# A change to a kernel

A Trainium2 kernel in raw Bass. Each change is traced through the code before it is run; then its result is given, and at the end why.

## The inputs

From the reference program:

~~~python
kernel_name = 'mk_flamingo_gated_d2_seqx_r4_1937d4'
~~~

The reference program's inputs, by name, type and shape:

~~~text
x: float32 [16, 256, 256]
ctx_1024: float32 [16, 77, 256]
mask_1x1xSxS2_fk0: float32 [1, 1, 256, 77]
mask_BxS2_bf0: bool [16, 77]
g_xattn: float32 [2]
g_ffn: float32 [2]
L0_xattn_Wq: float32 [256, 256]
L0_xattn_bq: float32 [256]
L0_xattn_Wk: float32 [256, 256]
L0_xattn_bk: float32 [256]
L0_xattn_Wv: float32 [256, 256]
L0_xattn_bv: float32 [256]
L0_xattn_Wp: float32 [256, 256]
L0_xattn_bp: float32 [256]
L0_ffn_gate_w: float32 [8, 256]
L0_ffn_w1: float32 [8, 256, 256]
L0_ffn_b1: float32 [8, 256]
L0_ffn_w2: float32 [8, 256, 256]
L0_ffn_b2: float32 [8, 256]
L0_ffn_w3: float32 [8, 256, 256]
L0_ffn_b3: float32 [8, 256]
L0_ffn_sw1: float32 [256, 256]
L0_ffn_sb1: float32 [256]
L0_ffn_sw2: float32 [256, 256]
L0_ffn_sb2: float32 [256]
L0_ffn_sw3: float32 [256, 256]
L0_ffn_sb3: float32 [256]
L1_xattn_Wq: float32 [256, 256]
L1_xattn_bq: float32 [256]
L1_xattn_Wk: float32 [256, 256]
L1_xattn_bk: float32 [256]
L1_xattn_Wv: float32 [256, 256]
L1_xattn_bv: float32 [256]
L1_xattn_Wo: float32 [256, 256]
L1_xattn_bo: float32 [256]
L1_xattn_ln1_g: float32 [256]
L1_xattn_ln1_b: float32 [256]
L1_xattn_W1: float32 [256, 1024]
L1_xattn_b1: float32 [1024]
L1_xattn_W2: float32 [1024, 256]
L1_xattn_b2: float32 [256]
L1_xattn_ln2_g: float32 [256]
L1_xattn_ln2_b: float32 [256]
L1_ffn_ln1_g: float32 [256]
L1_ffn_ln1_b: float32 [256]
L1_ffn_w1: float32 [1024, 256]
L1_ffn_b1: float32 [1024]
L1_ffn_ln2_g: float32 [1024]
L1_ffn_ln2_b: float32 [1024]
L1_ffn_w2: float32 [256, 1024]
L1_ffn_b2: float32 [256]
~~~

## The kernel

This version passes the check below. Parts that the changes do not touch are left out, as marked.

~~~python
import numpy as np
from contextlib import ExitStack
import concourse.bass as bass
from concourse import mybir
from concourse.alu_op_type import AluOpType as ALU
F32 = mybir.dt.float32
F32R = mybir.dt.float32r
U8 = mybir.dt.uint8
U32 = mybir.dt.uint32
I32 = mybir.dt.int32
ACT = mybir.ActivationFunctionType
AX = mybir.AxisListType
P = 128
BATCH, SEQ, DIM = 16, 256, 256
# ... lines 15 to 17 left out
HEADS, HD = 16, 16
EXPERTS = 8
KC = DIM // P
TILES = BATCH * SEQ // P
# ... lines 22 to 27 left out
MT = 4
MB = TILES // MT
MN = MT * P
HID = 1024
HC = HID // P
# ... lines 33 to 40 left out
ROUTED = TILES + EXPERTS - 1
SORTED = BT * ROUTED
# ... lines 43 to 53 left out
SHARED = BATCH - LATE
ALL = ROUTED + LATE
HALF = TILES // 2
RINGS = 4
# ... lines 58 to 74 left out
def after(engine, semaphore, value):
    if not (isinstance(value, int) and value <= 0):
        engine.wait_ge(semaphore, value)
class Block:
    def __init__(self, n, parity, half, base=0):
        self.n, self.z, self.half, self.base = n, parity, half, base
        self.count = n + base
    def next(self):
        return Block(self.n + 1, 1 - self.z, self.half + self.z, self.base)
    def last(self):
        return Block(self.n - 1, 1 - self.z, self.half - (1 - self.z), self.base)
def paired_blocks(engine, count, body, base=0, reach=1):
    body(Block(0, 0, 0, base), False, reach)
    with engine.Fori(0, (count - 1 - reach) // 2) as i:
        body(Block(2 * i + 1, 1, i, base), True, reach)
        body(Block(2 * i + 2, 0, i + 1, base), True, reach)
    for n in range(count - reach, count):
        body(Block(n, n % 2, n // 2, base), True, count - 1 - n)
# ... lines 93 to 103 left out
    for w1, w3, w2 in [[i[f"L0_ffn_sw{n}"] for n in (1, 3, 2)]] + [[i[f"L0_ffn_w{n}"][e] for n in (1, 3, 2)] for e in range(EXPERTS)]:
# ... lines 105 to 137 left out
def flamingo_kernel(nc, d, out):
# ... lines 139 to 144 left out
    with root:
        def sb(scope, name, shape, dt=F32):
            return scope.enter_context(nc.sbuf_tensor("s_" + name, shape, dt))
        def sem(name):
            return root.enter_context(nc.semaphore(name))
        x = sb(root, "x", [P, TILES, DIM])
        ident = sb(root, "ident", [P, P])
# ... lines 152 to 157 left out
        gates_raw = sb(root, "gates_raw", [P, 4])
        gates = sb(root, "gates", [P, 4])
        slots = sb(root, "slots", [P, TILES, 2], U32)
        tokens = sb(root, "tokens", [P, SORTED], U32)
# ... lines 162 to 167 stand in the diff
            ap = ones[:, 0:1]
            for _ in shape[2:]:
                ap = ap.unsqueeze(1)
            return ap.broadcast_to(shape)
        class AttentionSignals:
# ... lines 173 to 217 left out
            y_ps = sem("a_y_ps")
# ... lines 219 to 292 left out
        def split_bias(dve, bias, parts, split, count):
            dve.tensor_tensor(bias[:], bias[:], parts[:].bitcast(F32), ALU.subtract).then_inc(split, 1)
            dve.wait_ge(split, count + 1)
            dve.tensor_scalar(bias[:], bias[:], ident[:, 1:2], None, ALU.mult).then_inc(split, 1)
            dve.wait_ge(split, count + 2)
            dve.scalar_tensor_tensor(parts[:], parts[:].bitcast(F32), ident[:, 0:1], bias[:], ALU.mult, ALU.add).then_inc(split, 1)
        def attention_on_vector(dve, a, z_kept, additive_mask, tail=None, late=None):
            def weight_residue(n):
                part, i = WA_SPLIT[n]
                dve.wait_ge(a.w_round, 3 * a.stage + n + 1)
                dve.tensor_tensor(a.w_lo[:, part].rearrange("p k n -> p (k n)"), a.w_raw[:, i],
                                  a.w_hi[:, part].bitcast(F32).rearrange("p k n -> p (k n)"),
                                  ALU.subtract).then_inc(a.w_split, 1)
# ... lines 306 to 328 left out
            def x_residue(b):
                dve.wait_ge(a.x_round, b.count + 1)
                dve.tensor_tensor(a.x_lo[:].rearrange("p k n -> p (k n)"), a.misc,
                                  a.x_hi[:].bitcast(F32).rearrange("p k n -> p (k n)"),
                                  ALU.subtract).then_inc(a.x_split, 1)
# ... lines 334 to 363 left out
            def less_max(b, j):
# ... lines 365 to 368 left out
                dve.tensor_tensor(a.prob[j % 2][:].rearrange("p (c h) n -> p c h n", c=2), s,
                                  mx.unsqueeze(3).broadcast_to([P, 2, HPC // 2, CTXP]),
                                  ALU.subtract).then_inc(a.scores_read, 1)
# ... lines 372 to 380 left out
            def o_residue(b):
                dve.wait_ge(a.o_round, b.count + 1)
                dve.tensor_tensor(a.o_lo[:].rearrange("p k n -> p (k n)"), a.o_t_bank,
                                  a.o_hi[:].bitcast(F32).rearrange("p k n -> p (k n)"),
                                  ALU.subtract).then_inc(a.o_split, 1)
            def residual(b):
                dve.wait_ge(a.y_ps, b.count + 1)
                y = a.misc.rearrange("p (t c) -> p t c", t=BT)
                if a.stage == 0:
                    dve.wait_ge(a.ln_kept, b.count + 1)
                    dve.scalar_tensor_tensor(tiles(b), y, gates[:, 0:1], tiles(b), ALU.mult,
                                             ALU.add).then_inc(a.y_done, 1)
                else:
                    kept = z_kept[:, bass.ds(BT * b.n, BT), :]
                    dve.wait_ge(a.ln_kept, b.count + 1)
                    dve.tensor_tensor(kept, y, kept, ALU.add).then_inc(a.y_done, 1)
# ... lines 397 to 471 left out
            def body(b, behind, ahead):
# ... lines 473 to 521 left out
            final = Block(BATCH - 1, 1, (BATCH - 2) // 2, a.base)
# ... lines 523 to 532 left out
        def attention_on_scalar(act, a, z_kept, ffn_tokens=None, ffn_bias=None, ffn_gelu=None, ffn_rounded=None):
# ... lines 534 to 559 left out
            def exponential(b, j):
# ... lines 561 to 564 left out
                act.activation(tail.rearrange("p (h n) -> p h n", n=TAIL), a.prob[j % 2][:, :, MAIN:], ACT.Exp,
                               scale=HD ** -0.5).then_inc(a.exp_done, 1)
# ... lines 567 to 590 left out
            def body(b, behind, ahead):
# ... lines 592 to 618 left out
            final = Block(BATCH - 1, 1, (BATCH - 2) // 2, a.base)
# ... lines 620 to 636 left out
        def attention_on_tensor(pe, a, last_of_mixture=None, ffn_transpose=None, ffn_up=None):
# ... lines 638 to 665 left out
            def score(b, j):
# ... lines 667 to 673 left out
                for i in range(3):
                    for c in range(2):
                        rows = slice(c * P // 2, (c + 1) * P // 2)
# ... lines 677 to 753 left out
            def body(b, behind, ahead):
# ... lines 755 to 787 left out
            final = Block(BATCH - 1, 1, (BATCH - 2) // 2, a.base)
# ... lines 789 to 801 left out
        def attention_on_gpsimd(pool, a, z_kept, side_job):
# ... lines 803 to 881 left out
            def body(b, behind, ahead):
# ... lines 883 to 1129 left out
        def mixture_on_scalar(act, m, next_loads, next_weights):
            def normed(b):
                act.wait_ge(m.ln_rstd, b.n + 1)
                for t in range(BT):
                    tile = BT * b.n + t
                    last = act.activation(m.xn[:, tile, :], x[:, tile, :], ACT.Identity, bias=m.shift[b.z][:, t:t + 1],
                                          scale=m.rstd[b.z][:, t:t + 1])
# ... lines 1137 to 1167 left out
            def tile_values(g):
                act.wait_ge(m.rows_built, g + 1)
                after(act, m.placed_ps, 2 * (g - RINGS + 1) if g >= RINGS else 0)
                for pair in range(4):
                    for v in range(2):
                        last = act.activation(m.tile_values[g % RINGS][:, pair, v, :], m.tile_hot[g % RINGS][:, pair, :], ACT.Copy,
                                              scale=m.values[:, 2 * g + pair // 2, pair % 2, v:v + 1])
# ... lines 1175 to 1221 left out
            def output(n):
                act.wait_ge(m.y_ps, SHARED + n + 1)
                after(act, m.tile_out[n % 2], 16 * (n // 2))
                for t in range(BT):
                    last = act.activation(m.tile_y[n % 2][:, t, :], m.routed_y_bank[n % 2][:, t], ACT.Copy,
                                          scale=m.tile_weight[:, BT * n + t:BT * n + t + 1])
# ... lines 1228 to 1258 left out
        def mixture_on_vector(dve, m, mask_of_next):
# ... lines 1260 to 1338 left out
            def hot(g):
# ... lines 1340 to 1348 left out
                rows = dve.tensor_tensor(m.row_hot[g % RINGS], m.numbers[:, 0:P].unsqueeze(1).broadcast_to([P, 4, P]),
                                         row.unsqueeze(2).broadcast_to([P, 4, P]), ALU.is_equal)
                if scaled:
                    dve.wait_ge(m.route, count[0])
                    values = m.values[:, 2 * g:2 * (g + 1)].rearrange("p t s v -> p (t s) v")
                    rows = dve.tensor_tensor(m.tile_values[g % RINGS], m.tile_hot[g % RINGS].unsqueeze(2).broadcast_to([P, 4, 2, SORTED]),
# ... lines 1355 to 1379 left out
            def add(b):
                dve.wait_ge(m.y_ps, b.n + 1)
                xb = tiles(b)
# ... lines 1383 to 1491 left out
            def late_add(n):
                dve.wait_ge(m.y_ps, SHARED + n + 1)
                dve.wait_ge(m.y_done, SHARED + n)
                xb = tiles(nth(SHARED + n - ROUTED))
# ... lines 1496 to 1508 left out
        def mixture_on_tensor(pe, m):
# ... lines 1510 to 1556 left out
            def shared_up(b):
# ... lines 1558 to 1566 left out
                last.then_inc(m.up_done, 1)
# ... lines 1568 to 1624 left out
            def up(g, j):
                z = (g.z + j) % 2
                n = GROUP * g.n + j
                pe.wait_ge(m.up_copied, n + 1)
                pe.wait_ge(m.t_split, n + 1)
                after(pe, m.gated, SHARED + n - 1)
                hi, lo = ([m.up_w[z][:, (2 * k + lower) * MOE_CHUNK:(2 * k + lower + 1) * MOE_CHUNK] for k in range(KC)] for lower in range(2))
                for gate in range(2):
                    for o in range(KC):
                        cut = slice(gate * DIM + o * P, gate * DIM + (o + 1) * P)
                        last = product(pe, m.routed_up_ps[z][:, gate, o], [(hi[k][:, cut], lo[k][:, cut], m.x_hi[z][:, k], m.x_lo[z][:, k])
                                                                          for k in range(KC)])
                last.then_inc(m.up_done, 1)
            def down(g, j):
                z = (g.z + j) % 2
                n = GROUP * g.n + j
                w = weights(g, j)
                hi, lo = (part(w, 2 * KC + lower).rearrange("p (k c) -> p k c", k=KC) for lower in range(2))
                pe.wait_ge(m.chosen_done, n + 1)
                pe.wait_ge(m.h_split, SHARED + n + 1)
                pe.wait_ge(m.y_done, SHARED + n - 1)
                for t in range(BT):
                    tile = slice(t * P, (t + 1) * P)
                    product(pe, m.routed_y_bank[z][:, t], [(m.h_hi[z][:, k, tile], m.h_lo[z][:, k, tile], hi[:, k], lo[:, k])
                                                           for k in range(KC)], stop=False)
                    last = pe.matmul(m.routed_y_bank[z][:, t], m.choice[j][:], m.bias_parts[:, 2 * DIM:], start=False, stop=True)
                last.then_inc(m.y_ps, 1)
# ... lines 1652 to 1657 left out
            def late_up(n):
# ... lines 1659 to 1666 left out
                last.then_inc(m.up_done, 1)
            def late_down(n):
                z = n % 2
                pe.wait_ge(m.h_split, SHARED + n + 1)
# ... lines 1671 to 1676 left out
                last.then_inc(m.y_ps, 1)
# ... lines 1678 to 1707 left out
        class FeedForward(ParameterSignals):
            def __init__(self, scope, w_raw):
# ... lines 1710 to 1720 left out
                self.const_done = sem("f_const_done")
                self.y_sum = sem("f_y_sum")
                self.bn2_done = sem("f_bn2_done")
# ... lines 1724 to 1726 left out
                self.ln2_rstd = sem("f_ln2_rstd")
                self.out_scaled = sem("f_out_scaled")
                self.out_ready = sem("f_out_ready")
                self.x_done = sem("f_x_done")
                self.x1_scaled = sem("f_x1_scaled")
                self.up_done = sem("f_up_done")
                self.gelu_done = sem("f_gelu_done")
                self.h_round = sem("f_h_round")
                self.h_split = sem("f_h_split")
                self.y_ps = sem("f_y_ps")
# ... lines 1737 to 1753 left out
        def ffn_on_scalar(act, f, tail_of_attention):
            ternary_first = Block(0, 0, 0, w.base)
            first = Block(0, 0, 0, f.base)
            def tokens_rounded(b):
                act.wait_ge(f.xt_ps, b.count + 1)
                bank = f.first_xt_bank if isinstance(b.n, int) and b.n == 0 else f.xt_bank
                act.activation(f.x_hi[b.z][:], bank, ACT.Copy).then_inc(f.x_round, 1)
# ... lines 1761 to 1763 left out
            def bias_rounded():
                act.wait_ge(f.small_in, 48)
                act.activation(f.bias_parts[:], f.bias[:], ACT.Copy).then_inc(f.bias_round, 1)
            def gelu(b, m):
                at = HC * b.n + m
                act.wait_ge(f.up_done, at + 1)
                after(act, f.h_split, at - 3)
                act.activation(f.h[m % 4][:], f.up_ps[m % 4], ACT.Gelu,
                               bias=cols[:, COL_FB1 + m:COL_FB1 + m + 1]).then_inc(f.gelu_done, 1)
            def rounded(b, m):
                at = HC * b.n + m
                act.wait_ge(f.gelu_done, at + 1)
                act.activation(f.h_hi[m % 4][:], f.h[m % 4][:], ACT.Copy).then_inc(f.h_round, 1)
            tail_of_attention(first_tokens, bias_rounded, lambda m: gelu(first, m), lambda m: rounded(first, m))
            def body(b, behind, ahead):
                for m in range(HC):
# ... lines 1780 to 1782 left out
                    if m == 3 and not behind:
                        act.activation(f.out_g[:], f.norm2[:, 0], ACT.Copy, scale=gates[:, 1:2])
                        act.activation(f.out_b[:], f.norm2[:, 1], ACT.Copy, scale=gates[:, 1:2]).then_inc(f.const_done, 1)
# ... lines 1786 to 1793 left out
            paired_blocks(act, MB, body, f.base)
        def ffn_on_gpsimd(pool, f):
# ... lines 1796 to 1798 left out
            def norm_2(b):
                pool.wait_ge(f.ln2_stats, b.n + 1)
                pool.tensor_tensor(f.rstd2[:], f.var2[:], neghalf[:, 0:MT], ALU.pow).then_inc(f.ln2_rstd, 1)
            norm_1(Block(0, 0, 0, f.base))
# ... lines 1803 to 1813 stand in the diff
                        pool.wait_ge(a1.pv_ps, UNITS * 2 * BATCH)
                    if m == 1 and not behind:
                        pool.wait_ge(a1.ot_ps, 2 * BATCH)
                    if m == 2 and not behind:
                        pool.wait_ge(a1.y_ps, 2 * BATCH)
                    pool.tensor_tensor(f.h_lo[m % 4][:], f.h[m % 4][:], f.h_hi[m % 4][:].bitcast(F32),
                                       ALU.subtract).then_inc(f.h_split, 1)
            paired_blocks(pool, MB, body, f.base)
            return lambda: norm_2(Block(MB - 1, 1, (MB - 2) // 2, f.base))
# ... lines 1823 to 1850 left out
        def ffn_on_vector(dve, f, tail_of_attention):
            def x_residue(b):
                dve.wait_ge(f.x_round, b.count + 1)
                bank = f.first_xt_bank if isinstance(b.n, int) and b.n == 0 else f.xt_bank
                dve.tensor_tensor(f.x_lo[b.z][:], bank, f.x_hi[b.z][:].bitcast(F32),
                                  ALU.subtract).then_inc(f.x_split, 1)
            def sums(b):
                dve.wait_ge(f.y_ps, b.n + 1)
# ... lines 1859 to 1864 left out
            def stats_2(b):
                dve.wait_ge(f.y_sum, b.n + 1)
                for t in range(MT):
                    last = dve.bn_stats(f.stats2[:, t, :], f.y[:, t])
                last.then_inc(f.bn2_done, 1)
            def aggregate_2(b, covered):
                if not covered:
                    dve.wait_ge(f.bn2_done, b.n + 1)
                for t in range(MT):
                    last = dve.bn_aggr(f.mv2[:, t, :], f.stats2[:, t, :])
                last.then_inc(f.agg2_done, 1)
                dve.wait_ge(f.agg2_done, b.n + 1)
                dve.tensor_scalar(f.var2[:], f.mv2[:, :, 1], EPS, None, ALU.add).then_inc(f.ln2_stats, 1)
            def scale_2(b):
                for t in range(MT):
                    last = dve.scalar_tensor_tensor(f.y[:, t], f.y[:, t], f.mv2[:, t, 0:1], f.out_g[:], ALU.subtract, ALU.mult)
                last.then_inc(f.out_scaled, 1)
            def shift_2(b):
                dve.wait_ge(f.out_scaled, b.n + 1)
                dve.wait_ge(f.ln2_rstd, b.n + 1)
                for t in range(MT):
                    last = dve.scalar_tensor_tensor(f.y[:, t], f.y[:, t], f.rstd2[:, t:t + 1], f.out_b[:], ALU.mult, ALU.add)
                last.then_inc(f.out_ready, 1)
            def residual(b):
                dve.wait_ge(f.out_ready, b.n + 1)
                xb = x[:, bass.ds(MT * b.n, MT), :]
                dve.tensor_tensor(xb, xb, f.y[:], ALU.add).then_inc(f.x_done, 1)
# ... lines 1892 to 1903 left out
            def body(b, behind, ahead):
                if behind:
                    sums(b.last())
# ... lines 1907 to 1914 stand in the diff
                    stats_1(dve, f, b.next())
                if behind:
                    aggregate_2(b.last(), ahead)
                if not ahead:
                    ternary_aggregate(dve, w, ternary_first)
# ... lines 1920 to 1925 stand in the diff
                if not ahead:
                    ternary_norm(dve, w, ternary_first)
                if behind:
                    residual(b.last())
                if not behind:
                    ternary_codes_on_vector(dve, w, lambda: x_residue(b.next()))
                    dve.wait_ge(f.const_done, 1)
                elif ahead:
                    x_residue(b.next())
                if not ahead:
                    ternary_rows_on_vector(dve, w)
                    dve.wait_ge(w.ln_done, ternary_first.count + 1)
                    ternary_stats(dve, w, ternary_first.next())
                    ternary_aggregate(dve, w, ternary_first.next())
                    ternary_residue(dve, w, ternary_first)
            ternary_first = Block(0, 0, 0, w.base)
            paired_blocks(dve, MB, body, f.base)
            final = Block(MB - 1, 1, (MB - 2) // 2, f.base)
            sums(final)
            ternary_norm(dve, w, ternary_first.next())
# ... lines 1946 to 1955 stand in the diff
            def transpose_x(b):
                pe.wait_ge(f.ln_done, b.count + 1)
                after(pe, f.x_split, b.count)
                bank = f.first_xt_bank if isinstance(b.n, int) and b.n == 0 else f.xt_bank
                for k in range(KC):
                    for t in range(MT):
                        last = pe.transpose(bank[:, k, t * P:(t + 1) * P], f.x1[b.z][:, t, k * P:(k + 1) * P], ident[:])
                last.then_inc(f.xt_ps, 1)
            def up(b, m):
                part = slice(m * P, (m + 1) * P)
                pe.wait_ge(f.x_split, b.count + 1)
                after(pe, f.gelu_done, HC * b.n + m - 3)
                product(pe, f.up_ps[m % 4], [(w1[0][:, k, part], w1[1][:, k, part], f.x_hi[b.z][:, k], f.x_lo[b.z][:, k])
                                                for k in range(KC)]).then_inc(f.up_done, 1)
            def down(b, m):
                if m == 0:
                    after(pe, f.y_sum, b.n)
                    for half in range(2):
                        pe.matmul(f.y_ps_bank[:, half].rearrange("p (t c) -> p t c", c=DIM), ones_r[:],
                                  f.bias_parts[:].unsqueeze(1).broadcast_to([P, 2, DIM]), start=True, stop=False,
                                  skip_group_check=True)
                pe.wait_ge(f.h_split, HC * b.n + m + 1)
                for t in range(MT):
                    part = slice(t * P, (t + 1) * P)
                    last = product(pe, f.y_ps_bank[:, t // 2, t % 2 * DIM:(t % 2 + 1) * DIM],
                                   [(f.h_hi[m % 4][:, part], f.h_lo[m % 4][:, part], w2[0][:, m], w2[1][:, m])],
                                   start=False, stop=m == HC - 1)
                if m == HC - 1:
                    last.then_inc(f.y_ps, 1)
            first = Block(0, 0, 0, f.base)
            tail_of_attention(lambda: transpose_x(first), lambda m: up(first, m))
            def body(b, behind, ahead):
                if behind:
                    up(b, 0)
                    up(b, 1)
                for m in range(2, HC):
                    if behind or m > 3:
                        up(b, m)
                    if m == 2 and not behind:
# ... lines 1995 to 2001 stand in the diff
                if not behind:
                    pe.wait_ge(w.size_done, 1)
                    pe.wait_ge(a1.y_done, 2 * BATCH + 1)
                if ahead:
                    transpose_x(b.next())
                down(b, HC - 2)
                down(b, HC - 1)
            paired_blocks(pe, MB, body, f.base)
        class Ternary(ParameterSignals):
            def __init__(self, scope):
# ... lines 2012 to 2042 left out
                self.up_done = sem("r_up_done")
                self.gelu_done = sem("r_gelu_done")
                self.gh_done = sem("r_gh_done")
                self.bn2_done = sem("r_bn2_done")
# ... lines 2047 to 2049 left out
                self.ht_ps = sem("r_ht_ps")
                self.h_round = sem("r_h_round")
                self.h_split = sem("r_h_split")
                self.y_ps = sem("r_y_ps")
                self.centred = sem("r_centred")
                self.x_shift = sem("r_x_shift")
                self.x_done = sem("r_x_done")
            def work_buffers(self, work):
# ... lines 2058 to 2071 left out
                self.stats2 = [sb(work, f"t_stats2{z}", [P, 2, 6]) for z in four]
                self.mv2 = [sb(work, f"t_mv2{z}", [P, 2]) for z in four]
                self.var2 = [sb(work, f"t_var2{z}", [P, 1]) for z in four]
                self.rstd2 = [sb(work, f"t_rstd2{z}", [P, 1]) for z in four]
                self.rg = [sb(work, f"t_rg{z}", [P, 1]) for z in four]
                self.h_hi = [sb(work, f"t_h_hi{z}", [P, HC, P], F32R) for z in two]
                self.h_lo = [sb(work, f"t_h_lo{z}", [P, HC, P], F32R) for z in two]
# ... lines 2079 to 2084 stand in the diff
        def ternary_weights_on_tensor(pe, w):
            pe.wait_ge(w.sums_done, 1)
            pe.matmul(w.total, ones[:], w.sums[:], start=True, stop=True).then_inc(w.total_ps, 1)
        def ternary_sums_on_vector(dve, w):
            dve.wait_ge(w.raw_in, 32)
            for n in range(2):
                last = dve.tensor_reduce(w.sums[:, n:n + 1], w.raw[:, n], AX.X, ALU.add, apply_absolute_value=True)
            last.then_inc(w.sums_done, 1)
        def ternary_codes_on_vector(dve, w, residue_of_second):
# ... lines 2094 to 2099 left out
            dve.tensor_scalar(w.size[:], w.total, 1.0 / (HID * DIM), 1e-5, ALU.mult, ALU.max).then_inc(w.size_done, 1)
# ... lines 2101 to 2112 left out
            dve.tensor_scalar(w.b1[:], w.b1[:], w.scale[:, 0:1], None, ALU.mult).then_inc(w.scale_done, 1)
# ... lines 2114 to 2129 left out
        def x_rounded(act, w, b):
            act.wait_ge(w.x_affine, KC * (b.n + 1))
            act.activation(w.x_hi[b.z][:], w.xa[:], ACT.Copy).then_inc(w.x_round, 1)
        def ternary_on_scalar(act, w):
            def bias_laid(t):
                act.activation(w.up_ps[:, t % 2].rearrange("p b n -> p (b n)"), w.b1[:], ACT.Copy).then_inc(w.biased, 1)
# ... lines 2136 to 2138 left out
            act.wait_ge(f.y_ps, MB)
            def gelu(b, t):
                at = MT * b.n + t
                act.wait_ge(w.up_done, at + 1)
                after(act, w.gh_done, at - 1)
# ... lines 2144 to 2149 stand in the diff
                after(act, w.y_ps, at - 1)
                act.activation(w.h_hi[t % 2][:], w.ht_bank.rearrange("p b (k n) -> p (b k) n", n=P),
                               ACT.Copy).then_inc(w.h_round, 1)
            def body(b, behind, ahead):
                for t in range(MT):
# ... lines 2155 to 2161 stand in the diff
                    if t >= 1:
                        rounded(b, t - 1)
                    elif behind:
                        rounded(b.last(), MT - 1)
# ... lines 2166 to 2172 stand in the diff
        def ternary_on_gpsimd(pool, w, last_norm_of_ffn):
            def scale_h(b, t):
                at = MT * b.n + t
                pool.wait_ge(w.gelu_done, at + 1)
                after(pool, w.ht_ps, at - 1)
                pool.tensor_tensor(w.gh[t % 2][:], w.h[t % 2][:], w.g2[:], ALU.mult).then_inc(w.gh_done, 1)
            def norm_2(b, t):
                at = MT * b.n + t
                pool.wait_ge(w.agg2_done, at + 1)
                pool.tensor_tensor(w.var2[t][:], w.mv2[t][:, 1:2], eps_tile[:, 0:1], ALU.add).then_inc(w.norm_step, 1)
                pool.wait_ge(w.norm_step, 2 * at + 1)
                pool.tensor_tensor(w.rstd2[t][:], w.var2[t][:], neghalf[:, 0:1], ALU.pow).then_inc(w.norm_step, 1)
                pool.wait_ge(w.norm_step, 2 * at + 2)
                pool.tensor_tensor(w.rg[t][:], w.rstd2[t][:], w.neg_gate[:], ALU.mult).then_inc(w.rg_done, 1)
            def shift(b, half):
                pool.wait_ge(w.ln_done, b.count + 1)
                xb = x[:, bass.ds(MT * b.n + half * MT // 2, MT // 2), :]
                pool.tensor_tensor(xb, xb, w.shift_row[:].unsqueeze(1).broadcast_to([P, MT // 2, DIM]),
                                   ALU.add).then_inc(w.x_shift, 1)
            pool.wait_ge(w.ter_in, 48)
            ternary_inverse_std(pool, w, Block(1, 1, 0, w.base))
# ... lines 2194 to 2213 stand in the diff
                last = dve.bn_stats(w.stats1[:, t, :], x[:, bass.ds(MT * b.n + t, 1), :])
            last.then_inc(w.bn_done, 1)
        def ternary_aggregate(dve, w, b):
            if isinstance(b.n, int):
                dve.wait_ge(w.bn_done, b.count + 1)
            for t in range(MT):
                last = dve.bn_aggr(w.mv1[:, t, :], w.stats1[:, t, :])
            last.then_inc(w.agg1_done, 1)
            dve.wait_ge(w.agg1_done, b.n + 1)
            dve.tensor_scalar(w.var1[:], w.mv1[:, :, 1], 1.0 + EPS, EPS * EPS, ALU.mult, ALU.add).then_inc(w.ln_stats, 1)
        def ternary_norm(dve, w, b):
            dve.wait_ge(w.ln_rstd, b.count + 1)
            after(dve, w.xk_ps, KC * b.n)
            for t in range(MT):
                last = dve.tensor_scalar(w.xn[:, t, :], x[:, bass.ds(MT * b.n + t, 1), :].rearrange("p o c -> p (o c)"),
                                         w.mv1[:, t, 0:1], w.rstd1[:, t:t + 1], ALU.subtract, ALU.mult)
            last.then_inc(w.ln_done, 1)
        def ternary_residue(dve, w, b):
# ... lines 2232 to 2244 stand in the diff
                dve.bn_aggr(w.mv2[t][:], w.stats2[t][:].rearrange("p c s -> p (c s)")).then_inc(w.agg2_done, 1)
            def residue(b, t):
# ... lines 2247 to 2258 stand in the diff
                    dve.wait_ge(w.x_shift, 2 * b.n + t // 2 + 1)
                xt = x[:, bass.ds(at, 1), :].rearrange("p o c -> p (o c)")
                dve.scalar_tensor_tensor(xt, w.y[:], w.rg[t][:], xt, ALU.mult, ALU.add).then_inc(w.x_done, 1)
            def rows():
                dve.wait_ge(w.rows_ps, 1)
                dve.tensor_copy(w.mean_row[:], w.rows_ps_bank[:, 0])
                dve.tensor_scalar(w.shift_row[:], w.b2[:], gates[:, 3:4], None, ALU.mult).then_inc(w.rows_done, 1)
                dve.wait_ge(w.rows_done, 1)
                dve.scalar_tensor_tensor(w.shift_row[:], w.rows_ps_bank[:, 1], w.gate[:], w.shift_row[:], ALU.mult,
                                         ALU.add).then_inc(w.rows_done, 1)
            def body(b, behind, ahead):
# ... lines 2270 to 2306 stand in the diff
            after(pe, w.x_affine, KC * b.n + k)
            for t in range(MT):
                last = pe.transpose(w.xt_bank[:, t * P:(t + 1) * P], w.xn[:, t, k * P:(k + 1) * P], ident[:])
            last.then_inc(w.xk_ps, 1)
# ... lines 2311 to 2317 stand in the diff
                for c in range(2):
                    n = slice(c * 512, (c + 1) * 512)
                    ps = w.up_ps[:, t % 2, c]
                    for k in range(KC):
# ... lines 2322 to 2328 stand in the diff
                if isinstance(b.n, int) and at == 0:
                    pe.wait_ge(f.y_sum, MB)
                after(pe, w.h_split, at)
# ... lines 2332 to 2344 stand in the diff
                pe.wait_ge(w.x_affine, KC)
                for n in range(2):
                    for k in range(HC):
                        pe.matmul(w.rows_ps_bank[:, n], w.rows_hi[:, n, k], w2[:, k], start=k == 0, stop=False)
                        last = pe.matmul(w.rows_ps_bank[:, n], w.rows_lo[:, n, k], w2[:, k], start=False, stop=k == HC - 1)
                last.then_inc(w.rows_ps, 1)
            pe.wait_ge(w.scale_done, 1)
            def body(b, behind, ahead):
# ... lines 2353 to 2359 stand in the diff
                        transpose_h(b, t - 1)
                    elif behind:
                        transpose_h(b.last(), MT - 1)
                    if t == 2 and ahead:
# ... lines 2364 to 2366 left out
                    if t >= 2:
                        down(b, t - 2)
                    elif behind:
# ... lines 2370 to 2378 stand in the diff
        normed_scope = root.enter_context(ExitStack())
        sb(normed_scope, "moe_last_place", [P, (EXPERTS + 1) * EXPERT_COLS - 2 * MOE_CHUNK], F32R)
        normed_t = [sb(normed_scope, f"normed_t{z}", [P, MOE_CHUNK]) for z in range(2)]
# ... lines 2382 to 2413 left out
        def _(sp):
# ... lines 2415 to 2422 left out
            def spread(a, b):
                sp.wait_ge(a.k_split, b.count + 1)
                for h in range(HPC):
                    rows = slice(h * HD, (h + 1) * HD)
                    sp.dma_start(a.kd[b.z][rows, :, :, h % (HPC // 2), :].bitcast(F32), a.k_parts[b.z][rows].bitcast(F32)).then_inc(a.kd_in[b.z], 16)
# ... lines 2428 to 2436 left out
            def body(b, behind, ahead):
# ... lines 2438 to 2451 left out
            def body(b, behind, ahead):
# ... lines 2453 to 2470 left out
            for b in range(BATCH):
                sp.wait_ge(w.x_done, BT * (b + 1))
# ... lines 2473 to 2475 left out
        def _(pool):
            pool.memset(ident[:], 0.0).then_inc(pool_const, 1)
# ... lines 2478 to 2491 left out
            def split_moe(b):
# ... lines 2493 to 2496 left out
                pool.tensor_tensor(lo, moe_raw[b.z][:], hi.bitcast(F32), ALU.subtract).then_inc(side_split, 1)
            attention_on_gpsimd(pool, a0, None, split_moe)
            mixture_on_gpsimd(pool, mix)
            def split_ffn(b):
# ... lines 2501 to 2504 left out
                pool.tensor_tensor(ffn_lo[:, part], ffn_raw[b.z][:], ffn_hi[:, part].bitcast(F32),
                                   ALU.subtract).then_inc(side_split, 1)
# ... lines 2507 to 2510 left out
        def _(act):
# ... lines 2512 to 2520 left out
            act.activation(ones_r[:], ones[:], ACT.Copy).then_inc(consts_done, 1)
# ... lines 2522 to 2526 left out
            for n, (part, i) in enumerate(WA_SPLIT):
                act.wait_ge(a0.w_in[i], 16)
                act.activation(a0.w_hi[:, part].rearrange("p k n -> p (k n)"), a0.w_raw[:, i], ACT.Copy).then_inc(a0.w_round, 1)
# ... lines 2530 to 2539 left out
            def second_weights(n):
                part, i = WA_SPLIT[n]
                act.wait_ge(a1.w_in[i], 32)
                act.activation(a1.w_hi[:, part].rearrange("p k n -> p (k n)"), a1.w_raw[:, i], ACT.Copy).then_inc(a1.w_round, 1)
# ... lines 2544 to 2549 left out
        def _(dve):
# ... lines 2551 to 2564 left out
            end_of_ffn = ffn_on_vector(dve, f, lambda tail: attention_on_vector(dve, a1, z_sum, None, tail, late))
# ... lines 2566 to 2583 left out
~~~

## The check

Each version is built for the chip and then run in the instruction-level simulator with its race detector on. The run must end, and the outputs must be finite and agree with the reference within bounds. A version can fail by a data race, a semaphore race, a deadlock, NaN or inf, wrong values, a read of memory that it has not written, or a refusal by the build. The simulator fills memory that was never written with NaN and refuses most reads of bytes that still belong to an earlier tile.

## Change 1, to the kernel above

~~~diff
--- before.py
+++ after.py
@@ -162,6 +162,7 @@
         PSUM = root.enter_context(nc.psum_tensor("PSUM", [P, 8, 512], F32))
         consts_in = sem("consts_in")
         consts_done = sem("consts_done")
+        f_x_biased = sem("f_x_biased")
         pool_const = sem("pool_const")
         gates_done = sem("gates_done")
         def one(shape):
@@ -1803,11 +1804,15 @@
             def body(b, behind, ahead):
                 for m in range(HC):
                     at = HC * b.n + m
-                    if m == 1 and behind:
+                    if m == 2 and behind:
                         norm_2(b.last())
                     if m == 2 and not ahead:
                         ternary_inverse_std(pool, w, Block(0, 0, 0, w.base))
-                    if m == 1 and ahead:
+                    if m == HC - 2 and not ahead:
+                        pool.wait_ge(f.const_done, 1)
+                        xb = x[:, MT * b.n:MT * (b.n + 1), :]
+                        pool.tensor_tensor(xb, xb, f.out_b[:].unsqueeze(1).broadcast_to([P, MT, DIM]), ALU.add).then_inc(f_x_biased, 1)
+                    if m == 2 and ahead:
                         norm_1(b.next())
                     pool.wait_ge(f.h_round, at + 1)
                     if m == 0 and not behind:
@@ -1907,8 +1912,6 @@
                     stats_2(b.last())
                 if not ahead:
                     ternary_stats(dve, w, ternary_first)
-                if not behind:
-                    ternary_sums_on_vector(dve, w)
                 if ahead:
                     if behind:
                         dve.wait_ge(f.bn2_done, b.n)
@@ -1920,6 +1923,8 @@
                 if ahead:
                     aggregate_1(dve, f, b.next())
                     apply_1(dve, f, b.next())
+                if not behind:
+                    ternary_sums_on_vector(dve, w)
                 if behind:
                     scale_2(b.last())
                     shift_2(b.last())
@@ -1946,10 +1951,16 @@
             def last_stats():
                 stats_2(final)
                 aggregate_2(final, False)
-            def last_residual():
-                residual(final)
+            def last_sum():
+                dve.wait_ge(f.out_scaled, MB)
+                dve.wait_ge(f.ln2_rstd, MB)
+                dve.wait_ge(f_x_biased, 1)
+                for t in range(MT):
+                    xt = x[:, MT * final.n + t, :]
+                    last = dve.scalar_tensor_tensor(xt, f.y[:, t], f.rstd2[:, t:t + 1], xt, ALU.mult, ALU.add)
+                last.then_inc(f.x_done, 1)
                 dve.wait_ge(f.x_done, MB)
-            return last_stats, lambda: scale_2(final), lambda: shift_2(final), last_residual
+            return last_stats, lambda: scale_2(final), last_sum
         def ffn_on_tensor(pe, f, tail_of_attention):
             w1 = [both[:, 0:KC * HID].rearrange("p (k n) -> p k n", k=KC) for both in (ffn_hi, ffn_lo)]
             w2 = [both[:, KC * HID:].rearrange("p (k n) -> p k n", k=HC) for both in (ffn_hi, ffn_lo)]
@@ -1995,7 +2006,7 @@
                         up(b, 3)
                         pe.wait_ge(f.bias_split, 3)
                     down(b, m - 2)
-                    if m == HC - 3 and not behind:
+                    if m == HC - 2 and not behind:
                         ternary_weights_on_tensor(pe, w)
                     if m >= HC - KC and not ahead:
                         ternary_transpose(pe, w, Block(0, 0, 0, w.base), m - (HC - KC))
@@ -2079,6 +2090,7 @@
                 self.up_ps = PSUM[:, 0:4, :].rearrange("p (z b) n -> p z b n", z=2)
                 self.ht_bank = PSUM[:, 4:6, :]
                 self.y_bank = PSUM[:, 6, 0:DIM]
+                self.last_y_bank = PSUM[:, 7, 0:DIM]
                 self.xt_bank = PSUM[:, 7, :]
                 self.rows_ps_bank = PSUM[:, 6:8, 0:DIM]
                 self.total = PSUM[:, 7, 0:2]
@@ -2144,6 +2156,19 @@
                 after(act, w.bn2_done, at - 1)
                 act.activation(w.h[t % 2][:], w.up_ps[:, t % 2].rearrange("p b n -> p (b n)"), ACT.Gelu,
                                scale=w.size[:, 0:1]).then_inc(w.gelu_done, 1)
+            def last_gelu():
+                act.wait_ge(w.gh_done, MT * MB - 2)
+                act.wait_ge(w.bn2_done, MT * MB - 2)
+                for c in range(2):
+                    act.wait_ge(w.up_done, MT * MB + c)
+                    act.activation(w.h[1][:, c * 512:(c + 1) * 512], w.up_ps[:, 1, c], ACT.Gelu,
+                                   scale=w.size[:, 0:1]).then_inc(w.gelu_done, 1)
+            def last_rounded():
+                act.wait_ge(w.y_ps, MT * MB - 2)
+                for c in range(2):
+                    act.wait_ge(w.ht_ps, MT * MB + c)
+                    act.activation(w.h_hi[1][:, c * HC // 2:(c + 1) * HC // 2], w.up_ps[:, 0, c].rearrange("p (k n) -> p k n", n=P),
+                                   ACT.Copy).then_inc(w.h_round, 1)
             def rounded(b, t):
                 at = MT * b.n + t
                 act.wait_ge(w.ht_ps, at + 1)
@@ -2155,7 +2180,10 @@
                     if t == 3 and ahead:
                         x_affine(act, w, b.next(), 1)
                         x_rounded(act, w, b.next())
-                    gelu(b, t)
+                    if t == MT - 1 and not ahead:
+                        last_gelu()
+                    else:
+                        gelu(b, t)
                     if ahead or t < 2:
                         act.wait_ge(w.gelu_done, MT * b.n + t + 1)
                         bias_laid(t)
@@ -2166,7 +2194,7 @@
                     if t == 2 and ahead:
                         x_affine(act, w, b.next(), 0)
             paired_blocks(act, MB, body, w.base)
-            rounded(Block(MB - 1, 1, (MB - 2) // 2, w.base), MT - 1)
+            last_rounded()
         def ternary_inverse_std(pool, w, b):
             pool.wait_ge(w.ln_stats, b.count + 1)
             pool.tensor_tensor(w.rstd1[:], w.var1[:], neghalf[:, 0:MT], ALU.pow).then_inc(w.ln_rstd, 1)
@@ -2194,20 +2222,21 @@
             pool.wait_ge(f.y_sum, MB)
             def body(b, behind, ahead):
                 for t in range(MT):
-                    scale_h(b, t)
+                    if t < MT - 1 or ahead:
+                        scale_h(b, t)
                     if t == 1 and not behind:
                         last_norm_of_ffn()
                     if t >= 1:
                         norm_2(b, t - 1)
                     elif behind:
                         norm_2(b.last(), MT - 1)
-                    if t == 0 and ahead and behind:
-                        ternary_inverse_std(pool, w, b.next())
+                    if t == 3 and ahead > 1:
+                        ternary_inverse_std(pool, w, b.next().next())
                     if t == 1 and not behind:
                         pool.wait_ge(w.rows_done, 2)
                     if t in (1, 2):
                         shift(b, t - 1)
-            paired_blocks(pool, MB, body, w.base)
+            paired_blocks(pool, MB, body, w.base, 3)
             norm_2(Block(MB - 1, 1, (MB - 2) // 2, w.base), MT - 1)
         def ternary_stats(dve, w, b):
             for t in range(MT):
@@ -2232,13 +2261,30 @@
             dve.wait_ge(w.x_round, b.count + 1)
             dve.tensor_tensor(w.x_lo[b.z][:], w.xa[:], w.x_hi[b.z][:].bitcast(F32), ALU.subtract).then_inc(w.x_split, 1)
         def ternary_on_vector(dve, w, end_of_ffn):
-            last_stats, last_scale, last_shift, last_residual = end_of_ffn
+            last_stats, last_scale, last_sum = end_of_ffn
             def stats_2(b, t):
                 at = MT * b.n + t
                 dve.wait_ge(w.gelu_done, at + 1)
                 for c in range(2):
                     last = dve.bn_stats(w.stats2[t][:, c], w.h[t % 2][:, c * 512:(c + 1) * 512])
                 last.then_inc(w.bn2_done, 1)
+            def last_tile(b):
+                t = MT - 1
+                halves = [slice(c * 512, (c + 1) * 512) for c in range(2)]
+                dve.wait_ge(w.ht_ps, MT * MB - 2)
+                for c in range(2):
+                    dve.wait_ge(w.gelu_done, MT * MB + c)
+                    dve.tensor_tensor(w.gh[1][:, halves[c]], w.h[1][:, halves[c]], w.g2[:, halves[c]], ALU.mult).then_inc(w.gh_done, 1)
+                dve.bn_stats(w.stats2[t][:, 0], w.h[1][:, halves[0]])
+                residue(b, t - 1)
+                dve.bn_stats(w.stats2[t][:, 1], w.h[1][:, halves[1]]).then_inc(w.bn2_done, 1)
+                residual(b, t - 2)
+            def last_residues():
+                for c in range(2):
+                    dve.wait_ge(w.h_round, MT * MB + c)
+                    part = slice(c * HC // 2, (c + 1) * HC // 2)
+                    dve.tensor_tensor(w.h_lo[1][:, part], w.up_ps[:, 0, c].rearrange("p (k n) -> p k n", n=P),
+                                      w.h_hi[1][:, part].bitcast(F32), ALU.subtract).then_inc(w.h_split, 1)
             def aggregate_2(b, t):
                 if isinstance(b.n, int):
                     dve.wait_ge(w.bn2_done, MT * b.n + t + 1)
@@ -2247,12 +2293,12 @@
                 dve.wait_ge(w.h_round, MT * b.n + t + 1)
                 dve.tensor_tensor(w.h_lo[t % 2][:], w.ht_bank.rearrange("p b (k n) -> p (b k) n", n=P),
                                   w.h_hi[t % 2][:].bitcast(F32), ALU.subtract).then_inc(w.h_split, 1)
-            def residual(b, t):
+            def residual(b, t, last_tile=False):
                 at = MT * b.n + t
                 dve.wait_ge(w.y_ps, at + 1)
                 dve.wait_ge(w.rg_done, at + 1)
                 after(dve, w.x_done, at)
-                dve.scalar_tensor_tensor(w.y[:], w.mean_row[:], w.mv2[t][:, 0:1], w.y_bank, ALU.mult,
+                dve.scalar_tensor_tensor(w.y[:], w.mean_row[:], w.mv2[t][:, 0:1], w.last_y_bank if last_tile else w.y_bank, ALU.mult,
                                          ALU.subtract).then_inc(w.centred, 1)
                 dve.wait_ge(w.centred, at + 1)
                 if t % 2 == 0:
@@ -2270,37 +2316,39 @@
                 for t in range(MT):
                     if t == 3 and ahead:
                         ternary_residue(dve, w, b.next())
-                    stats_2(b, t)
                     if t == 0 and not behind:
                         last_stats()
-                    if t == 0 and ahead and behind:
-                        ternary_stats(dve, w, b.next())
+                    if t == MT - 1 and not ahead:
+                        last_tile(b)
+                        continue
+                    stats_2(b, t)
                     if t == 1 and not behind:
-                        rows()
+                        last_scale()
                     if t >= 1:
                         residue(b, t - 1)
                     elif behind:
                         residue(b.last(), MT - 1)
-                    if t == 1 and ahead and behind:
-                        ternary_norm(dve, w, b.next())
-                    if t == 2 and not behind:
-                        last_scale()
+                    if t == 1 and not behind:
+                        rows()
                     if t >= 2:
                         residual(b, t - 2)
                     elif behind:
                         residual(b.last(), t - 2 + MT)
                     aggregate_2(b, t)
                     if t == 2 and not behind:
-                        last_shift()
-                    if t == 3 and not behind:
-                        last_residual()
+                        last_sum()
                     if t == 0 and ahead and behind:
-                        ternary_aggregate(dve, w, b.next())
-            paired_blocks(dve, MB, body, w.base)
+                        ternary_norm(dve, w, b.next())
+                    if t == 2 and ahead > 1:
+                        ternary_stats(dve, w, b.next().next())
+                    if t == 3 and ahead > 1:
+                        ternary_aggregate(dve, w, b.next().next())
+            paired_blocks(dve, MB, body, w.base, 3)
             final = Block(MB - 1, 1, (MB - 2) // 2, w.base)
-            residue(final, MT - 1)
+            last_residues()
+            aggregate_2(final, MT - 1)
             residual(final, MT - 2)
-            residual(final, MT - 1)
+            residual(final, MT - 1, True)
         def ternary_transpose(pe, w, b, k):
             if k == 0:
                 pe.wait_ge(w.ln_done, b.count + 1)
@@ -2311,7 +2359,7 @@
         def ternary_on_tensor(pe, w):
             w1 = w.code[:, 0].rearrange("p (k n) -> p k n", k=KC)
             w2 = w.code[:, 1].rearrange("p (k n) -> p k n", k=HC)
-            def up(b, t):
+            def up(b, t, last_tile=False):
                 part = slice(t * P, (t + 1) * P)
                 pe.wait_ge(w.x_split, b.count + 1)
                 pe.wait_ge(w.biased, MT * b.n + t + 1)
@@ -2322,7 +2370,8 @@
                         pe.matmul(ps, w.x_hi[b.z][:, k, part], w1[:, k, n], start=False, stop=False, skip_group_check=True)
                         last = pe.matmul(ps, w.x_lo[b.z][:, k, part], w1[:, k, n], start=False, stop=k == KC - 1,
                                          skip_group_check=True)
-                last.then_inc(w.up_done, 1)
+                    if c == 1 or last_tile:
+                        last.then_inc(w.up_done, 1)
             def transpose_h(b, t):
                 at = MT * b.n + t
                 pe.wait_ge(w.gh_done, at + 1)
@@ -2332,13 +2381,25 @@
                 for k in range(HC):
                     last = pe.transpose(w.ht_bank[:, k // 4, k % 4 * P:(k % 4 + 1) * P], w.gh[t % 2][:, k * P:(k + 1) * P], ident[:])
                 last.then_inc(w.ht_ps, 1)
-            def down(b, t):
+            def transpose_last_h():
+                pe.wait_ge(w.gelu_done, MT * MB - 1)
+                for c in range(2):
+                    pe.wait_ge(w.gh_done, MT * MB + c)
+                    for k in range(HC // 2):
+                        at = (c * HC // 2 + k) * P
+                        last = pe.transpose(w.up_ps[:, 0, c, k * P:(k + 1) * P], w.gh[1][:, at:at + P], ident[:])
+                    last.then_inc(w.ht_ps, 1)
+            def down(b, t, last_tile=False):
                 at = MT * b.n + t
                 pe.wait_ge(w.h_split, at + 1)
-                after(pe, w.x_done, at)
+                bank = w.last_y_bank if last_tile else w.y_bank
+                if not last_tile:
+                    after(pe, w.x_done, at)
                 for k in range(HC):
-                    pe.matmul(w.y_bank, w.h_hi[t % 2][:, k], w2[:, k], start=k == 0, stop=False)
-                    last = pe.matmul(w.y_bank, w.h_lo[t % 2][:, k], w2[:, k], start=False, stop=k == HC - 1)
+                    if last_tile and k == HC // 2:
+                        pe.wait_ge(w.h_split, at + 2)
+                    pe.matmul(bank, w.h_hi[t % 2][:, k], w2[:, k], start=k == 0, stop=False)
+                    last = pe.matmul(bank, w.h_lo[t % 2][:, k], w2[:, k], start=False, stop=k == HC - 1)
                 last.then_inc(w.y_ps, 1)
             def rows():
                 pe.wait_ge(w.rows_split, 1)
@@ -2353,7 +2414,7 @@
                 for t in range(MT):
                     if t == 3 and ahead:
                         ternary_transpose(pe, w, b.next(), 1)
-                    up(b, t)
+                    up(b, t, not ahead and t == MT - 1)
                     if t == 1 and not behind:
                         rows()
                     if t >= 1:
@@ -2370,9 +2431,9 @@
                         down(b.last(), t - 2 + MT)
             paired_blocks(pe, MB, body, w.base)
             final = Block(MB - 1, 1, (MB - 2) // 2, w.base)
-            transpose_h(final, MT - 1)
+            transpose_last_h()
             down(final, MT - 2)
-            down(final, MT - 1)
+            down(final, MT - 1, True)
         weight_scope = root.enter_context(ExitStack())
         moe_w = sb(weight_scope, "moe_w", [P, (EXPERTS + 1) * EXPERT_COLS], F32R)
         weight_scope.close()
~~~

### Trace

1. Hunks in order.
 - `f_x_biased`: a new semaphore.
 - FFN on gpsimd: `norm_2`/`norm_1` move from m==1 to m==2. In block 7 at m==6, `out_b` is added to x[:, 28:32], and `f_x_biased` is incremented.
 - FFN on vector: `ternary_sums_on_vector` moves later. `last_shift`/`last_residual` become `last_sum`.
 - FFN on tensor: `ternary_weights_on_tensor` moves from m==5 to m==6.
 - Ternary class: `last_y_bank` = bank 7.
 - Ternary scalar: `last_gelu` and `last_rounded` work in halves (`up_done`, `gelu_done`, `ht_ps`, `h_round`).
 - Ternary gpsimd: no `scale_h` for tile 31; `ternary_inverse_std` runs two blocks ahead; reach 3.
 - Ternary vector: `last_tile` (writes `gh[1]`, increments `gh_done`), `last_residues`, reordered norms, reach 3.
 - Ternary tensor: last `up` increments twice; `transpose_last_h` targets banks 0 and 1; last `down` targets bank 7.

2. Constants: TILES = 16*256/128 = 32, MT = 4, MB = 8, HC = 8, KC = 2. `paired_blocks(..., 3)`: body(0, ahead 3), Fori of (8-1-3)//2 = 2 trips gives blocks 1 to 4, then 5, 6, 7 with ahead 2, 1, 0. Every block appears once. `ahead > 1` holds for 0 to 5, so stats, aggregate and inverse std cover blocks 2 to 7. Blocks 0 and 1 are handled in the FFN tail and at the start of `ternary_on_gpsimd`.

3. Is x[:, 28:32] overwritten by gpsimd while the FFN still reads it? At m==6 the pool has passed `pool.wait_ge(f.h_round, at + 1)` for m==5 of block 7. That depends on gelu, `up`, `x_split`, the transposes and `ln_done` of block 7, hence on `apply_1`, which stands behind the attention's reads of x in the vector queue. `pool.wait_ge(f.const_done, 1)` covers `out_b`. `last_sum` waits `f_x_biased` 1, `out_scaled` 8 and `ln2_rstd` 8 and writes the same tiles. Closed.

4. Do the moved FFN norms deadlock? The pool at m==2 needs `h_round` of m==1, from `up(b, 1)`, which precedes anything the vector engine would withhold. `shift_2` waits `ln2_rstd` from pool m==2. In block 0, `apply_1(b.next())` needs pool m==2, then the sums run, and the tensor engine at m==6 waits `sums_done`. No cycle appears in the printed lines.

5. Do the two-ahead stats overwrite live `mv1`/`rstd1`? In block 1, `ternary_norm` of block 2 runs at t==0; stats of block 3 run at t==2 and its aggregate at t==3, later on the same vector queue and behind the wait for `w.centred` in `residual`. The pool writes `rstd1` of block 3 only after `ln_stats`, incremented after that norm. In the Fori, `ternary_aggregate` skips its own `bn_done` wait, but `residual` at t==3 waits `w.centred`, incremented by a vector instruction behind the stats in the strict FIFO. Closed. The norm also waits `xk_ps`, so `xn` is free.

6. Final-tile counts, tile 31:
 - `up_done`: 31 after tile 30, then 32 and 33; `last_gelu` waits 32, 33.
 - `gelu_done`: 32, 33; `last_tile` waits both.
 - `ht_ps`: 32, 33 against `last_rounded`.
 - `h_round`: 32, 33 against `last_residues`.
 - `h_split`: 32, 33 against `down`, which waits at+1 = 32, then at+2 = 33 at k==4.
 Each of these has one incrementing engine in the printed lines, and the values agree.

7. Banks: `transpose_last_h` writes banks 0 and 1 after `gelu_done` 31, when gelu of tile 30 (t%2 = 0) has read them. No bias is laid for t==2 of block 7, since `ahead or t < 2` is false. Scalar reads bank c after `ht_ps` 32+c, and vector reads it after `h_round` 32+c. `last_gelu` reads bank 2 while the tensor engine writes bank 3. Bank 7 last held `xt_bank` for block 7, read before `x_split` of block 7, which `up` waited for. No bank conflict is found.

8. Now `gh_done`. It was incremented only by the pool in `scale_h`. After the change the pool does tiles 0 to 30, 31 increments, and the vector engine does `dve.tensor_tensor(w.gh[1]..., w.g2...).then_inc(w.gh_done, 1)` twice. The tensor engine waits `pe.wait_ge(w.gh_done, at + 1)` with at = 30, that is 31, before transposing `gh[0]`. Question: is the pool's increment for tile 30 ordered before the vector's first increment?

9. Vector side, before its first increment: it waits `ht_ps` 30 and `gelu_done` 32. `ht_ps` 30 is tile 29's transpose, needing `gh_done` 30. `gelu_done` 32 needs `last_gelu`, which waits `gh_done` 30, `bn2_done` 30 and `up_done` 32. None names tile 30's scaling.

10. Could `up_done` 32 carry it? In block 7 at t==3 the tensor engine runs `up(b, 3)` before `transpose_h(b, 2)`. `up` waits `x_split` and `biased` 32 (from `bias_laid(1)`, after gelu of tile 29). The `gh_done` 31 wait comes later in its queue. At t==2 it handled `transpose_h(b, 1)` and `down(b, 0)`, which do not need tile 30 scaled.

11. Could earlier vector waits carry it? At t==2 the vector ran `stats_2(30)`, `residue(b, 1)`, `residual(b, 0)` and `aggregate_2`. `residual(b, 0)` waits `rg_done` 29 and `x_shift` 2*7+0+1 = 15. On the pool both come in t==1: `norm_2(b, 0)` and `shift(b, 0)`, ahead of `scale_h(b, 2)` at t==2. `residual(b, 1)`, needing `rg_done` 30, stands after the new multiplies in `last_tile`. Scalar's `rounded(b, 1)` at t==2 waits `ht_ps` 30. No chain reaches `scale_h` of tile 30.

12. Consequence: with pool count 30 and one vector increment, `gh_done` is 31 while `gh[0]` of tile 30 may still be being written. The wait for tile 30 can be met by either engine's increment. The pool starts after `gelu_done` 31 on 1024 columns, and the Trainium skill's GPSIMD page gives roughly 4.5 µs for a two-input op over 2048 fp32 elements. The vector works on 512 columns after a half-length gelu, so an overlap is plausible in time too. If the wrong increment meets the wait, `transpose_h` would also read `gh[0]` unordered.

13. Remaining places: `gh[1]` itself is safe through `ht_ps` 30; `h_hi[1]` through `y_ps` 30; `residual(final, 3, True)` reads bank 7 after `y_ps` 32. The vector queue in `last_tile` does the multiplies before `residue(b, 2)`, and scalar runs `rounded(b, 2)` after `last_gelu`, so no cycle arises. Bank and buffer checks stand.

14. Ranking: the only fault found is the second incrementer on `gh_done`, absent from any ordering with the pool's increment for tile 30. The unordered increments exist on every schedule; stale data in `gh[0]` is only possible on some. The forecast is that the race detector rejects the version on the `gh_done` semaphore, with a data race on `gh[0]` as the less likely name for it.

Verdict before the run: it fails with a semaphore race (chance of passing: 9 in 100).

### Result

The version failed with a semaphore race.

~~~text
SemaphoreRace: DVE (I-7418) increments semaphore 239:r_gh_done from 31 to 32 and is not ordered after PE (I-12581)'s wait for it >= 31, which can be met by Pool (I-2208) (incremented it to 31) and also by this update: on hardware the wait may pass after either.
~~~

## Trying a fix

Steps 8 to 12 found this: the message's Pool increment to 31 is `scale_h` of tile 30, and the DVE increment is the first multiply in `last_tile`. A wait for `gh_done` 31 before that multiply orders it after every increment counted by PE's wait.

~~~diff
--- before.py
+++ after.py
@@ -2273,4 +2273,5 @@
                 halves = [slice(c * 512, (c + 1) * 512) for c in range(2)]
                 dve.wait_ge(w.ht_ps, MT * MB - 2)
+                dve.wait_ge(w.gh_done, MT * MB - 1)
                 for c in range(2):
                     dve.wait_ge(w.gelu_done, MT * MB + c)
~~~

All 31 Pool increments now precede both vector increments, so PE's wait for 31 can only follow tile 30's scaling. The new wait needs `gelu_done` 31 and `ht_ps` 29 through Pool, and `agg2_done` 29 from an earlier vector step; none needs `last_tile`, so no cycle arises. Counts and buffers are unchanged. The remaining risk is a fault in the split final tile or reordered norms that the first error hid, though the run had already reached tile 31. Chance of passing: 88 in 100.

The patched version passed the check.

The pass confirms that the added wait orders both vector increments behind Pool's for tile 30, and that it brings no deadlock; the patched version was not run on a chip. It cures the fault and keeps the split last tile. It makes the vector engine's first half multiply wait for Pool's scaling of tile 30. A separate semaphore for the two halves would do without that wait (not run).

## Why change 1 failed

Before the change only Pool's `scale_h` incremented `gh_done`, so the order of one queue protected PE's waits. An increment that a wait did not count is safe when it is ordered after that wait, or after the increments that the wait counted; the message supplies the first half, and the second is how the checker judges order, as the pass bears out.

A chip could be harmed: the Trainium skill's overview says that the engines run in parallel and synchronize only through semaphores, so PE could transpose `gh[0]` while Pool still writes it (not run).

The trace in hindsight. The forecast was right. Steps 8 to 12 decided it. Step 6 is true as worded, since the semaphores it lists have one incrementing engine each, but its list left out `gh_done`, whose waits for 32 and 33 on PE it did not recount; step 8 supplies the second engine. Steps 3 and 4 lean on left-out lines of the FFN code; the lines that step 5 quotes are printed. The patched version passing settles in the simulator the open doubts of steps 3, 4, 5 and 7.

To carry over. When a change hands the last increments of a counting semaphore to another engine, check, for each wait that the old engine's increments are meant to meet, that the new engine's first increment is ordered after that wait or after the increments that it counts; otherwise the wrong engine can meet that wait.
